# A change to a kernel

A Trainium2 kernel in raw Bass. Each change is traced through the code before it is run; then its result is given, and at the end why.

## The inputs

The reference program's inputs, by name, type and shape:

~~~text
x: float32 [1250, 512]
src: int32 [20000]
dst: int32 [20000]
edge_attr_4: float32 [20000, 4]
edge_attr_8: float32 [20000, 8]
L0_gnn_Wq: float32 [512, 512]
L0_gnn_Wk: float32 [512, 512]
L0_gnn_Wv: float32 [512, 512]
L0_gnn_Wo: float32 [512, 512]
L0_gnn_ln1_g: float32 [512]
L0_gnn_ln1_b: float32 [512]
L0_gnn_ln2_g: float32 [512]
L0_gnn_ln2_b: float32 [512]
L0_gnn_W1: float32 [512, 256]
L0_gnn_b1: float32 [256]
L0_gnn_W2: float32 [256, 512]
L0_gnn_b2: float32 [512]
L0_ffn_gate_w: float32 [8, 512]
L0_ffn_gate_b: float32 [8]
L0_ffn_w1: float32 [8, 512, 2048]
L0_ffn_b1: float32 [8, 2048]
L0_ffn_w2: float32 [8, 2048, 512]
L0_ffn_b2: float32 [8, 512]
L1_gnn_W_up0: float32 [128, 128]
L1_gnn_W_up1: float32 [128, 128]
L1_gnn_W_mlp1: float32 [8, 64]
L1_gnn_W_mlp2: float32 [64, 64]
L1_gnn_W_mlp3: float32 [64, 64]
L1_gnn_W_mlp4: float32 [64, 512]
L1_gnn_W_out0: float32 [256, 128]
L1_gnn_W_out1: float32 [256, 128]
L1_ffn_Wr_sp: float32 [512, 8]
L1_ffn_br_sp: float32 [8]
L1_ffn_Wr_fq: float32 [512, 8]
L1_ffn_br_fq: float32 [8]
L1_ffn_Ws1: float32 [512, 256]
L1_ffn_bs1: float32 [256]
L1_ffn_Ws2: float32 [256, 512]
L1_ffn_bs2: float32 [512]
L1_ffn_W1_sp: float32 [8, 512, 256]
L1_ffn_b1_sp: float32 [8, 256]
L1_ffn_W2_sp: float32 [8, 256, 512]
L1_ffn_b2_sp: float32 [8, 512]
L1_ffn_W1_fq: float32 [8, 512, 256]
L1_ffn_b1_fq: float32 [8, 256]
L1_ffn_W2_fq: float32 [8, 256, 512]
L1_ffn_b2_fq: float32 [8, 512]
~~~

## The kernel

This version passes the check below. Parts that the changes do not touch are left out, as marked.

~~~python
import math
from contextlib import ExitStack
import concourse.bass as bass
from concourse import mybir
F32 = mybir.dt.float32
F16 = mybir.dt.float16
F32R = mybir.dt.float32r
I32 = mybir.dt.int32
U32 = mybir.dt.uint32
ALU = mybir.AluOpType
ACT = mybir.ActivationFunctionType
X_AXIS = mybir.AxisListType.X
NODES, DIM, EDGES = 1250, 512, 20000
P = 125
TILES = NODES // P
# ... lines 16 to 21 stand in the diff
ETAIL = EDGES - EMAIN * LANES
ECOLS = EMAIN + 1
# ... lines 24 to 35 left out
CHUNKS = [(0, 512), (512, 512), (1024, NODES - 1024)]
# ... lines 37 to 42 left out
TILE_PARTS = ((0, P // 8 * 8), (P // 8 * 8, P))
# ... lines 44 to 50 left out
MUL = 128
class Chain:
    def __init__(self, engine, done):
        self.engine, self.done, self.n = engine, done, 0
    def __call__(self, instruction):
        instruction.then_inc(self.done, 1)
        self.n += 1
        self.engine.wait_ge(self.done, self.n)
def gnn_moe_gnn_moe(nc, I, out):
# ... lines 60 to 64 left out
    def tile_in(stack, side="left"):
        return lambda name, shape, dt=F32: stack.enter_context(nc.sbuf_tensor(fresh(name), shape, dt, side=side))
    def bank_in(stack):
        return lambda name, shape, dt=F32: stack.enter_context(nc.psum_tensor(fresh(name), shape, dt))
    finished = []
    def sems_in(stack):
        def allocate(*names):
            handles = [nc.alloc_semaphore(name=fresh(n)) for n in names]
            stack.callback(finished.extend, handles)
            return handles
        return allocate
    def recycle():
        nc.clear_and_free_semaphores(finished)
        finished.clear()
        nc.all_engine_barrier()
    def row(ap):
        return ap.rearrange("(a n) -> a n", a=1)
    def dram(name, shape, dt=F32):
        return nc.dram_tensor(name, shape, dt, kind="Internal").ap()
    rec_dram = dram("rec_dram", (SLOTS, REC))
# ... lines 85 to 90 stand in the diff
    yout1 = {b: dram("yout1_" + b, (ROWS1, DIM)) for b in BANKS}
    with top:
        sb = tile_in(top)
        X = sb("X", [P, TILES, DIM])
        FT = sb("FT", [128, KC, NODES])
        ident = sb("ident", [128, 128])
        ones = sb("ones", [128, 128])
# ... lines 98 to 103 stand in the diff
        low = sb("low", [128, GROUPS])
        def front(KT, V, turnI, spotI, endI):
            with ExitStack() as st:
                sb, pb = tile_in(st), bank_in(st)
# ... lines 108 to 113 left out
                stats_done, root_done, applied, turned, turned_moved = sems_in(st)(
                    "ln_stats", "ln_root", "ln_applied", "x_turned", "turned_moved")
# ... lines 116 to 121 stand in the diff
                dstF, dst16, posF = sb("dstF", [LANES, ECOLS]), sb("dst16", [LANES, ECOLS], F16), sb("posF", [LANES, ECOLS])
                slotI, tileI = sb("slotI", [LANES, ECOLS], I32), sb("tileI", [LANES, ECOLS], I32)
# ... lines 124 to 126 left out
                EDGE_PARTS = [(0, 8), (8, 48), (48, ECOLS)]
# ... lines 128 to 132 left out
                def flat_part(tile, part):
                    c0, c1 = EDGE_PARTS[part]
                    return tile[:, BLOCKS * c0:BLOCKS * c1]
                def part_of(tile, part):
                    c0, c1 = EDGE_PARTS[part]
                    return flat_part(tile, part).rearrange("p (b c) -> p b c", c=c1 - c0)
                gI, start = sb("gI", [LANES, BLOCKS], I32), sb("start", [LANES, BLOCKS])
                numbers = sb("numbers", [LANES, GROUPS])
                odd, even = sb("odd", [LANES, GROUPS]), sb("even", [LANES, GROUPS])
                fill = sb("fill", [LANES, ETILES // FILLS, REC])
# ... lines 143 to 151 stand in the diff
                QK = 2 * KC * len(CHUNKS)
                def main_part(ap):
# ... lines 154 to 156 left out
                with nc.Block() as block:
                    @block.sync
                    def _(sp):
# ... lines 160 to 172 left out
                        x_rows = I["x"].rearrange("(t p) d -> p t d", p=P)
                        sp.dma_start(X[0:120], x_rows[0:120]).then_inc(x_in, 16)
# ... lines 175 to 186 stand in the diff
                        nc.gpsimd.memset(dstI[:, EMAIN:], -1)
                        nc.gpsimd.memset(a4[:, EMAIN, :], 0.0)
                        nc.gpsimd.memset(a8[:, EMAIN, :], 0.0).then_inc(blanked, 1)
                        nc.gpsimd.memset(again[:], 1.0).then_inc(again_ready, 1)
                        nc.gpsimd.memset(ident[:], 0.0)
# ... lines 192 to 215 left out
                        for c in range(ECOLS):
# ... lines 217 to 222 left out
                            if c > PACED and jobs_due > len(jobs) * (c - 1 - PACED) // (ECOLS - PACED):
                                pool.wait_ge(done, jobs_due)
# ... lines 225 to 233 left out
                    def _(dve):
# ... lines 235 to 284 left out
                        for part, (c0, c1) in enumerate(EDGE_PARTS):
# ... lines 286 to 298 left out
                            dve.sem_inc(pos_ready, 1)
# ... lines 300 to 317 left out
                        for m in range(KC * len(CHUNKS)):
                            n = KC * len(CHUNKS) + m
                            _, j, c0, cn = jobs[n]
                            dve.wait_ge(upper_moved, 2 * (m + 1))
                            for half in range(2):
                                mine, others = slice(DK * half, DK * (half + 1)), slice(DK * (1 - half), DK * (2 - half))
# ... lines 324 to 329 stand in the diff
                        pe.wait_ge(halves_ready, 1)
                        pe.wait_ge(hots_ready, len(EDGE_PARTS))
                        chunks = [(part, c, min(WIDE, c1 - c0 - c)) for part, (c0, c1) in enumerate(EDGE_PARTS) for c in range(0, c1 - c0, WIDE)]
# ... lines 333 to 339 left out
                        for t in range(TILES):
                            pe.wait_ge(applied, t + 1)
# ... lines 342 to 346 left out
                            last.then_inc(turned, 1)
                        pe.wait_ge(turned_moved, TILES)
                        for n, (which, j, c0, cn) in enumerate(jobs):
                            if n in (0, QK // 2, QK):
                                pe.wait_ge(w_in[which], 16)
                            if n >= 8:
                                pe.wait_ge(moved, min(n - 7, QK))
                            if n >= QK + 8:
                                pe.wait_ge(v_moved, n - 7 - QK)
                            for k in range(KC):
                                if which < 2:
                                    last = nc.tensor.matmul(ps[:, n % 8, 0:cn], W[which][:, k, 128 * j:128 * (j + 1)],
                                                            HT[:, k, c0:c0 + cn], start=k == 0, stop=k == KC - 1)
                                else:
# ... lines 361 to 366 stand in the diff
                        nc.scalar.activation(recs[:, :, 4:8], a4[:], ACT.Copy).then_inc(recs_ready, 1)
                        nc.scalar.activation(recs[:, :, 8:16], a8[:], ACT.Copy).then_inc(recs_ready, 1)
                        act.wait_ge(stats_done, 1)
                        nc.scalar.activation(root[:], mv[:, :, 1], ACT.Sqrt, bias=tiny[:P, :]).then_inc(root_done, 1)
                        for t in range(TILES):
                            act.wait_ge(turned, t + 1)
                            nc.scalar.activation(HT[:, :, P * t:P * (t + 1)],
                                                 ps[:, t % 4, 0:KC * P].rearrange("p (k c) -> p k c", k=KC),
                                                 ACT.Copy).then_inc(turned_moved, 1)
                        for n, (which, j, c0, cn) in enumerate(jobs):
                            act.wait_ge(done, n + 1)
                            if which == 0:
                                if j >= 2 and c0 == 0:
                                    act.wait_ge(q_stored[j % 2], 32 * (j // 2))
                                nc.scalar.activation(QT[:, j % 2, c0:c0 + cn], ps[:, n % 8, 0:cn], ACT.Copy,
                                                     scale=1.0 / math.sqrt(DK)).then_inc(moved, 1)
                            elif which == 1:
                                for half in range(2):
                                    mine = slice(DK * half, DK * (half + 1))
                                    nc.scalar.activation(KT[mine, 2 * j + half, c0:c0 + cn], ps[mine, n % 8, 0:cn], ACT.Copy
# ... lines 387 to 392 stand in the diff
                stats_done, root_done, steps, params, applied = sems_in(st)(
# ... lines 394 to 400 left out
                with nc.Block() as block:
# ... lines 402 to 411 left out
                    def _(dve):
# ... lines 413 to 421 left out
                        if gain is None:
                            for t in range(TILES):
                                nc.vector.tensor_scalar(dst[:, t, :], src[:, t, :], mv[:, t, 0:1], rstd[:, t:t + 1],
                                                        ALU.subtract, ALU.mult).then_inc(applied, 1)
                        else:
                            dve.wait_ge(params, 32)
                            for t in range(TILES):
                                step(nc.vector.scalar_tensor_tensor(out=dst[:, t, :], in0=src[:, t, :], scalar=mv[:, t, 0:1],
                                                                    in1=gainB[:], op0=ALU.subtract, op1=ALU.mult))
                                nc.vector.scalar_tensor_tensor(out=dst[:, t, :], in0=dst[:, t, :], scalar=rstd[:, t:t + 1],
                                                               in1=shiftB[:], op0=ALU.mult, op1=ALU.add).then_inc(applied, 1)
                        if add_to is not None:
                            for t in range(TILES):
                                dve.wait_ge(applied, t + 1)
                                nc.vector.tensor_tensor(add_to[:, t, :], dst[:, t, :], add_to[:, t, :], ALU.add)
                    @block.scalar
                    def _(act):
                        act.wait_ge(stats_done, 1)
                        nc.scalar.activation(root[:], mv[:, :, 1], ACT.Sqrt, bias=tiny[:P, :]).then_inc(root_done, 1)
                        if act_part is not None:
                            act_part(act)
        def turning(stack, src, dst, chunks, ready=None):
            chunks = chunks or [lambda t, k=k: src[:, t, 128 * k:128 * (k + 1)] for k in range(KC)]
            ps = bank_in(stack)("ps", [128, 4, 512])
            turned, moved = sems_in(stack)("turned", "moved")
            n = len(chunks)
            def pe_part(pe):
                for t in range(TILES):
                    if ready is not None:
                        pe.wait_ge(ready, t + 1)
                    if t >= 4:
                        pe.wait_ge(moved, t - 3)
                    for k in range(n):
                        last = nc.tensor.transpose(ps[:, t % 4, P * k:P * (k + 1)], chunks[k](t), ident[:P, :P])
                    last.then_inc(turned, 1)
            def act_part(act):
                for t in range(TILES):
                    act.wait_ge(turned, t + 1)
                    nc.scalar.activation(dst[:, :, P * t:P * (t + 1)],
                                         ps[:, t % 4, 0:n * P].rearrange("p (k c) -> p k c", k=n),
                                         ACT.Copy).then_inc(moved, 1)
            return pe_part, act_part
        def query_tiles(stack):
            sb = tile_in(stack)
            QF = sb("QF", [128, HEADS, P])
            QS = [sb(f"QS{par}", [128, 2, HEADS, 128], F32R) for par in range(2)]
            q_loaded, upper_ready, tiles_scored, tick = sems_in(stack)("q_loaded", "q_upper_ready", "tiles_scored", "query_tick")
            q_split = sems_in(stack)("q_split0", "q_split1")
            def stage(sp, i):
                if not isinstance(i, int) or i > 0:
# ... lines 472 to 478 stand in the diff
                    pool.wait_ge(tiles_scored, i - 1)
                    pool.sem_inc(tick, 1)
                nc.gpsimd.tensor_copy(QS[par][:, 0, :, 0:P], QF[:]).then_inc(upper_ready, 1)
                pool.wait_ge(upper_ready, 2 * i + 1)
                nc.gpsimd.tensor_tensor(QS[par][:, 1, :, 0:P], QF[:], QS[par][:, 0, :, 0:P].bitcast(F32),
                                        ALU.subtract).then_inc(upper_ready, 1)
                pool.wait_ge(upper_ready, 2 * i + 2)
                pool.sem_inc(q_split[par], 1)
# ... lines 487 to 513 left out
        def count_edges(masks, stage, split, turnI, spotI, endI):
# ... lines 515 to 517 left out
            SET = 4
            AHEAD, SETS = CRING // SET, GROUPS // SET
            EARLY_ROUNDS = 4
            with ExitStack() as st:
                sb, pb = tile_in(st), bank_in(st)
                RECS = sb("recs_in", [128, ETILES, REC])
                PARTS_OF_RECS = ((0, SET * AHEAD * EARLY_ROUNDS), (SET * AHEAD * EARLY_ROUNDS, ETILES))
# ... lines 525 to 535 left out
                ps = pb("ps", [128, REGIONS * REGION])
# ... lines 537 to 542 left out
                with nc.Block() as block:
# ... lines 544 to 551 left out
                    def _(pool):
# ... lines 553 to 557 left out
                        def grant(g, k):
                            turn = pool.value_load(turnI[0:1, bass.ds(SET * g + SET, 1)], min_val=1, max_val=BLOCKS)
# ... lines 560 to 564 left out
                    def _(dve):
                        step = Chain(dve, steps)
                        nc.vector.memset(ps[:], 0.0).then_inc(cleared, 1)
                        def keys(part):
                            c0, c1 = PARTS_OF_RECS[part]
# ... lines 570 to 597 left out
                    def _(pe):
                        pe.wait_ge(cleared, 1)
                        pe.sem_inc(counted, CRING)
# ... lines 601 to 612 left out
                    def _(act):
                        act.wait_ge(numbered, 1)
                        act.sem_inc(evicted, REGIONS)
                        for b in range(BLOCKS):
                            i, half = b // 2, b % 2
# ... lines 618 to 624 left out
                            for odd in range(2):
                                nc.scalar.activation(masks(i)[HALFB * half:HALFB * half + rows, odd:NODES:2],
                                                     ps[HALFB * odd:HALFB * odd + rows, first:first + HALFN], ACT.Ln,
                                                     bias=least[HALFB * odd:HALFB * odd + rows, :], scale=4.0).then_inc(logged, 1)
                            if b + REGIONS < BLOCKS:
                                act.wait_ge(logged, 2 * (b + 1))
                                nc.scalar.activation(ps[:, first:first + HALFN], zeros[:, 0:1].to_broadcast([128, HALFN]),
                                                     ACT.Copy).then_inc(evicted, 1)
        def attend(KT, V, masks, T, QS, tiles_scored, q_split, stage, split, load_params):
            with ExitStack() as st:
                sb, pb = tile_in(st), bank_in(st)
                scored, masked, shifted, probs_ready, turned, copied, valued, inverse, normed, tick = sems_in(st)(
# ... lines 637 to 649 stand in the diff
                        for h in range(HEADS):
                            after = 2 * HEADS - 1 - (HEADS * par + h) if last else 2
                            earlier = HEADS * par + h if first else 3
                            step(r, par, h, earlier, after)
                def pairs_before(r, par, h):
                    return HEADS * r + PAIRS * par + (h - 1) // 2 if h % 2 else HEADS * r + PAIRS * par + (h - 2) // 2
                with nc.Block() as block:
# ... lines 657 to 675 stand in the diff
                    def _(pe):
                        def scores(par, h, pairs):
                            if h == 0:
                                pe.wait_ge(q_split[par], pairs)
                            for c0, cn in CHUNKS:
                                for part in range(2):
                                    last = nc.tensor.matmul(score_ps[:P, c0:c0 + cn], QS[par][:, part, h, 0:P],
                                                            KT[:, h, c0:c0 + cn], start=part == 0, stop=part == 1)
                            last.then_inc(scored, 1)
# ... lines 685 to 694 stand in the diff
                            for s in range(TILES // 2 * part, TILES // 2 * (part + 1)):
                                for half in range(2):
                                    last = nc.tensor.matmul(out_ps[DK * half:DK * (half + 1), par, P * q:P * (q + 1)],
                                                            V[:, s, DK * (2 * q + half):DK * (2 * q + half + 1)],
                                                            PT[:, (2 * q + half) % 4, s, :],
# ... lines 700 to 702 left out
                        def spread_inverse(par, tiles):
                            pe.wait_ge(inverse, 3 * tiles)
                            for q in range(PAIRS):
                                last = nc.tensor.transpose(out_ps[:, 1 - par, P * q:P * (q + 1)],
                                                           rz_wide[:, 2 * q:2 * q + 2, :].rearrange("p h c -> p (h c)"),
                                                           ident[:P, :P])
                            last.then_inc(spread, 1)
# ... lines 710 to 719 stand in the diff
                                if h == 2:
                                    pe.wait_ge(normed, i + 1)
                                values(par if h >= 2 else 1 - par, (h // 2 - 1) % PAIRS, h % 2)
                                if h == 1:
                                    spread_inverse(1 - par, i)
# ... lines 725 to 739 stand in the diff
                        for part in range(2):
                            values(1, PAIRS - 1, part)
                        spread_inverse(1, TILES)
                    @block.vector
                    def _(dve):
                        def deepen(i):
                            nc.vector.scalar_tensor_tensor(out=masks(i), in0=masks(i), scalar=2.5e28, in1=masks(i),
                                                           op0=ALU.mult, op1=ALU.min).then_inc(deepened, 1)
# ... lines 748 to 757 stand in the diff
                            nc.vector.tensor_scalar(mx[:, par, h:h + 1], mx[:, par, h:h + 1], -1.0, None,
                                                    ALU.mult).then_inc(shifted, 1)
                        def copy(n, h):
                            dve.wait_ge(turned, 2 * n + 1)
# ... lines 762 to 764 left out
                        def normalise(i, par):
                            dve.wait_ge(spread, i + 1)
                            dve.wait_ge(lifted, i + 1)
                            dve.sem_inc(tick, 1)
                            nc.vector.tensor_tensor(T[:, :, P * i:P * (i + 1)], T[:, :, P * i:P * (i + 1)],
                                                    out_ps[:, 1 - par, 0:PAIRS * P].rearrange("p (q c) -> p q c", q=PAIRS),
                                                    ALU.mult).then_inc(normed, 1)
                        def step(r, par, h, earlier, after):
# ... lines 773 to 779 stand in the diff
                                normalise(i - 1, 1 - par)
                            if after >= 1:
# ... lines 782 to 786 left out
                            if h == HEADS - 1:
                                dve.wait_ge(probs_ready, n + 1)
                                nc.vector.reciprocal(rz[:], z[:, par, :]).then_inc(inverse, 1)
                                nc.vector.tensor_scalar(has[:], mx[:, par, h:h + 1], 1e20, None, ALU.is_lt).then_inc(inverse, 1)
# ... lines 791 to 797 left out
                        for r in range(TILES // 2):
                            two_tiles(r, step, r == 0, r == TILES // 2 - 1)
                        normalise(TILES - 1, 1)
                    @block.scalar
# ... lines 802 to 808 stand in the diff
                            nc.scalar.activation(PT[:, h % 4, HALF:TILES, :],
                                                 turn_ps[:P, HALF * 128:TILES * 128].rearrange("p (s c) -> p s c", c=128)[:, :, 0:P],
                                                 ACT.Copy).then_inc(copied, 1)
                        def lift(i, par):
                            act.wait_ge(valued, PAIRS * (i + 1))
                            nc.scalar.activation(T[:, :, bass.ds(i * P, P)],
                                                 out_ps[:, par, 0:PAIRS * P].rearrange("p (q c) -> p q c", q=PAIRS),
                                                 ACT.Copy).then_inc(lifted, 1)
                        def step(r, par, h, earlier, after):
# ... lines 818 to 820 left out
                            if after >= 2:
                                ahead = (HEADS * par + h + 2) // HEADS
# ... lines 823 to 826 left out
                                copy(n + 1, h + 1)
                        exp(0, 0, 0)
# ... lines 829 to 835 stand in the diff
        def dense(N, probs, best, bestI, params, edge_work, sync_work, pool_work):
            turn_edges, lift_edges, edges_turned, edges_lifted = edge_work
            wide = [P, TILES, EXPERTS]
            CHOICE_PARTS = ((0, TILES),)
            with ExitStack() as st:
# ... lines 841 to 860 left out
                mx, zs, lg = sb("mx", [P, TILES]), sb("zs", [P, TILES]), sb("lg", wide)
                mix_ps, turn_ps, hid_ps = pb("mix_ps", [128, 2, 512]), pb("turn1_ps", [128, 512]), pb("hid_ps", [128, 512])
                y_ps, turn3_ps, gate_ps = pb("y_ps", [128, 512]), pb("turn3_ps", [128, 512]), pb("gate_ps", [128, 512])
                with nc.Block() as block:
# ... lines 865 to 969 left out
                    def _(act):
                        def sqrt(which, t, have, done):
                            act.wait_ge(have, t + 1)
                            nc.scalar.activation(root[:, which, t % 2:t % 2 + 1], mv[:, which, t % 2, 1:2], ACT.Sqrt,
                                                 bias=tiny[:P, :]).then_inc(done, 1)
# ... lines 975 to 980 left out
                        def relu(t):
# ... lines 982 to 984 left out
                            for m in range(2):
                                nc.scalar.activation(hT[:, t % 2, m, :], hid_ps[:, P * m:P * (m + 1)], ACT.Relu,
                                                     bias=bT[:, m:m + 1]).then_inc(relued, 1)
                        def apply3(t):
                            act.wait_ge(scaled3, t + 1)
                            nc.scalar.activation(N[:, t, :], X[:, t, :], ACT.Identity, scale=rstd[:, 2, t % 2:t % 2 + 1],
                                                 bias=shift3[:, t % 2:t % 2 + 1]).then_inc(normed3, 1)
# ... lines 992 to 1115 left out
        def edge_inputs(stack):
            sb = tile_in(stack)
            RECS = sb("RECS_mlp", [128, ETILES, REC])
            W1b, W2b, W3b = sb("W1b", [128, 4, 128]), sb("W2b", [128, 128]), sb("W3b", [128, 128])
            blank, loaded = sems_in(stack)("mlp_blank", "mlp_loaded")
            done = sems_in(stack)("layer_done0", "layer_done1")
# ... lines 1122 to 1128 left out
            def load(sp):
                sp.dma_start(RECS[:], rec_dram.rearrange("(p c) w -> p c w", p=128)).then_inc(loaded, 16)
                sp.wait_ge(blank, 1)
                for tile in range(8):
                    half = tile % 2
# ... lines 1134 to 1155 left out
        def edge_layers(stack, inputs, banks):
            RECS, W, done, out, fT, h1 = inputs
# ... lines 1158 to 1221 left out
                (zeroed,) = sems_in(st)("zeroed")
# ... lines 1223 to 1492 left out
                        def turn(r, b):
                            e = 2 * r + b
                            pe.wait_ge(x_loaded[b], 32 * (r + 1))
                            for c in range(2):
                                if not (isinstance(r, int) and e == 0):
                                    pe.wait_ge(back_moved, 2 * (e - 1) + c + 1)
                                for k in range(KC):
                                    last = nc.tensor.transpose(turn_ps[:, c, HALF0 * k:HALF0 * (k + 1)],
                                                               xe[b][:, c, 128 * k:128 * (k + 1)], ident[:HALF0, :HALF0])
                                last.then_inc(x_turned, 1)
# ... lines 1503 to 1617 left out
                def turn(t):
                    pe.wait_ge(normed, t + 1)
                    if t >= 1:
                        pe.wait_ge(moved, t)
                    chunks = [N[:, t % 2, 0:MUL]] + [N[:, t % 2, MUL + m:DIM:3] for m in range(3)]
                    for k in range(4):
                        last = nc.tensor.transpose(turn_ps[:, P * k:P * (k + 1)], chunks[k], ident[:P, :P])
                    last.then_inc(turned, 1)
# ... lines 1626 to 1692 left out
        def messages(MSG, picks):
# ... lines 1694 to 1698 left out
            with ExitStack() as st:
                sb, pb = tile_in(st), bank_in(st)
                RECS = sb("RECS", [128, ETILES, REC])
# ... lines 1702 to 1920 left out
                mx, zs, first_of = sb("mx", [P, 2 * TILES]), sb("zs", [P, 2 * TILES]), sb("first_of", [P, 2 * TILES])
# ... lines 1922 to 2219 left out
        def experts1(expertI, first, space, N_rows, slots_of_second, biases, picks, result):
# ... lines 2221 to 2224 left out
            with ExitStack() as st:
# ... lines 2226 to 2247 left out
                turn_ps, hid_ps = pb("turn_ps", [128, 2, 512]), pb("hid_ps", [128, 2, 512])
                back_ps, y_ps = pb("back_ps", [128, 2, 512]), pb("y_ps", [128, 2, 512])
                with nc.Block() as block:
# ... lines 2251 to 2253 left out
                    def _(sp):
# ... lines 2255 to 2261 left out
                        for n in range(N + 3):
# ... lines 2263 to 2270 left out
                            turn = (n - 3) // 2
# ... lines 2272 to 2310 left out
                    def _(pe):
                        def turn(n):
                            pe.wait_ge(rows_in[n % RING], 16 * (n // RING + 1))
                            if n >= 2:
                                pe.wait_ge(x_moved, n - 1)
                            for k in range(KC):
                                last = nc.tensor.transpose(turn_ps[:, n % 2, 128 * k:128 * (k + 1)],
                                                           xe[n % RING][:, 128 * k:128 * (k + 1)], ident[:])
                            last.then_inc(x_turned, 1)
                        def up(n):
                            W, _, loaded = resident[n // TT1]
# ... lines 2322 to 2340 left out
                        def down(n):
                            W = resident[n // TT1][1]
# ... lines 2343 to 2362 left out
                    def _(act):
                        def x_back(n):
# ... lines 2365 to 2370 left out
                        for s in range(N + 1):
                            if s + 1 < N:
                                x_back(s + 1)
                            if s >= 1:
# ... lines 2375 to 2377 left out
                                nc.scalar.activation(hidT[:, (s - 1) % 2], back_ps[:, (s - 1) % 2, 0:FF1].rearrange(
                                    "p (m n) -> p m n", m=FC), ACT.Copy).then_inc(hid_moved, 1)
# ... lines 2380 to 2383 left out
                    def _(dve):
                        def add(bank, t, rows):
                            nc.vector.scalar_tensor_tensor(out=X[:, t, :], in0=rows, scalar=picks[bank][2](t),
                                                           in1=X[:, t, :], op0=ALU.mult, op1=ALU.add).then_inc(added, 1)
# ... lines 2388 to 2412 left out
        first_params = ExitStack()
        with ExitStack() as attention:
            sb1 = tile_in(attention)
            KT, V = sb1("KT", [128, HEADS, NODES], F32R), sb1("V", [P, TILES, DIM])
# ... lines 2417 to 2422 stand in the diff
                return early_masks[:P, i, :] if i < EARLY else late_masks[:, i - EARLY, :]
            *params, load_params = dense_params(first_params, early_masks)
            QS, tiles_scored, q_split, stage, split = query_tiles(attention)
            count_edges(masks, stage, split, turnI, spotI, endI)
# ... lines 2427 to 2477 left out
~~~

## The check

Each version is built for the chip and then run in the instruction-level simulator with its race detector on. The run must end, and the outputs must be finite and agree with the reference within bounds. A version can fail by a data race, a semaphore race, a deadlock, NaN or inf, wrong values, a read of memory that it has not written, or a refusal by the build. The simulator fills memory that was never written with NaN and refuses most reads of bytes that still belong to an earlier tile.

## Change 1, to the kernel above

~~~diff
--- before.py
+++ after.py
@@ -16,6 +16,7 @@
 KC = DIM // 128
 HEADS, DK = 8, 64
 EARLY = 6
+RAW = 4
 LANES, EPP = 128, 1
 HALFB, BLOCKS, REGIONS, REGION, CRING = 64, 2 * TILES, 4, 1024, 12
 EMAIN = EDGES // LANES
@@ -85,6 +86,8 @@
     h3_dram = dram("h3_dram", (128, 512 * ECHUNKS))
     q_dram = dram("q_dram", (DK, HEADS, NODES))
     up_dram = dram("up_dram", (NODES, DIM))
+    raw_dram = dram("raw_dram", (RAW * HEADS, P, NODES))
+    x_dram = dram("x_dram", (P, TILES, DIM))
     xin0 = dram("xin0", (EXPERTS * ROWS0 + 2 * NODES, DIM))
     yout0 = dram("yout0", (EXPERTS * ROWS0, DIM))
     xin1 = {b: dram("xin1_" + b, (ROWS1, DIM)) for b in BANKS}
@@ -98,6 +101,8 @@
         before = sb("before", [128, 128])
         earlier = sb("earlier", [128, 128])
         zeros = sb("zeros", [128, DIM])
+        SLOT = TILES * DIM // 4
+        in_x = [X[:].rearrange("p t d -> p (t d)")[:, SLOT * u:SLOT * u + NODES] for u in range(4)]
         count = sb("count", [128, 128])
         tiny = sb("tiny", [128, 1])
         blockI = sb("blockI", [128, GROUPS + 1], I32)
@@ -116,6 +121,10 @@
                 done, moved, upper_moved, v_moved = sems_in(st)(
                     "product_done", "product_moved", "upper_moved", "values_moved")
                 q_stored = sems_in(st)("queries_stored0", "queries_stored1")
+                x_stored, upper_split, q_split, raw_scored = sems_in(st)("x_stored", "upper_split", "queries_split", "raw_scored")
+                q_back = sems_in(st)("queries_back0", "queries_back1")
+                raw_moved = sems_in(st)("raw_moved_by_act", "raw_moved_by_dve")
+                raw_stored = sems_in(st)(*[f"raw_stored{u}" for u in range(4)])
                 srcI, dstI = sb("srcI", [LANES, ECOLS], I32), sb("dstI", [LANES, ECOLS], I32)
                 a4, a8 = sb("a4", [LANES, ECOLS, 4]), sb("a8", [LANES, ECOLS, 8])
                 pos, recs = sb("pos", [LANES, ECOLS], I32), sb("recs", [LANES, ECOLS, REC])
@@ -143,9 +152,13 @@
                 stats, mv = sb("stats", [P, TILES, 6]), sb("mv", [P, TILES, 2])
                 root, rstd = sb("root", [P, TILES]), sb("rstd", [P, TILES])
                 HT, QT = FT, sb("QT", [128, 2, NODES])
-                W = [sb(f"Wqkv{i}", [128, KC, DIM]) for i in range(3)]
+                with ExitStack() as projecting:
+                    W = [tile_in(projecting)(f"Wqkv{i}", [128, KC, DIM]) for i in range(3)]
+                QS = [sb(f"QS{u}", [128, 2, HEADS, P], F32R) for u in range(2)]
                 ps = pb("ps", [128, 8, 512])
                 TOTALS = (6, 7)
+                raw_ps = [ps[:P, 3 * r:3 * r + 3, :].rearrange("p b n -> p (b n)") for r in range(2)]
+                QF = [QT[:].rearrange("p j n -> p (j n)")[:, HEADS * P * u:HEADS * P * (u + 1)] for u in range(2)]
                 PACED = 2 * BATCH
                 jobs = [(which, j, c0, cn) for which in range(2) for j in range(KC) for c0, cn in CHUNKS]
                 jobs += [(2, t, 0, DIM) for t in range(TILES)]
@@ -175,12 +188,28 @@
                         sp.dma_start(X[120:P], x_rows[120:P]).then_inc(x_in, 16)
                         for i, name in enumerate(("L0_gnn_Wq", "L0_gnn_Wk", "L0_gnn_Wv")):
                             sp.dma_start(W[i][:], I[name].rearrange("(k p) n -> p k n", p=128)).then_inc(w_in[i], 16)
+                        sp.wait_ge(applied, TILES)
+                        for p0, p1 in TILE_PARTS:
+                            sp.dma_start(x_dram[p0:p1], X[p0:p1]).then_inc(x_stored, 16)
                         for j in range(KC):
                             sp.wait_ge(moved, (j + 1) * len(CHUNKS))
                             for half in range(2):
                                 sp.dma_start(q_dram[:, 2 * j + half, :], QT[DK * half:DK * (half + 1), j % 2, :]).then_inc(q_stored[j % 2], 16)
                         for b in range(2):
                             sp.wait_ge(q_stored[b], 16 * KC)
+                        for i in range(RAW):
+                            if i >= 2:
+                                sp.wait_ge(q_split, i - 1)
+                            for half in range(2):
+                                sp.dma_start(QF[i % 2][DK * half:DK * (half + 1)].rearrange("p (h c) -> p h c", h=HEADS),
+                                             q_dram[:, :, P * i:P * (i + 1)]).then_inc(q_back[i % 2], 16)
+                        for n in range(RAW * HEADS):
+                            sp.wait_ge(raw_moved[n % 2], n // 2 + 1)
+                            for p0, p1 in TILE_PARTS:
+                                sp.dma_start(raw_dram[n, p0:p1, :], in_x[n % 4][p0:p1]).then_inc(raw_stored[n % 4], 16)
+                        sp.wait_ge(x_stored, 32)
+                        for u in range(4):
+                            sp.wait_ge(raw_stored[u], 32 * RAW * HEADS // 4)
                     @block.gpsimd
                     def _(pool):
                         nc.gpsimd.memset(srcI[:, EMAIN:], 0)
@@ -324,6 +353,19 @@
                                 last = nc.vector.tensor_tensor(KT[others, 2 * j + half, c0:c0 + cn], ps[mine, n % 8, 0:cn],
                                                                KT[mine, 2 * j + half, c0:c0 + cn].bitcast(F32), ALU.subtract)
                             last.then_inc(moved, 1)
+                        def split_lower(i):
+                            dve.wait_ge(upper_split, i + 1)
+                            nc.vector.tensor_tensor(QS[i % 2][:, 1], QF[i % 2].rearrange("p (h c) -> p h c", h=HEADS),
+                                                    QS[i % 2][:, 0].bitcast(F32), ALU.subtract).then_inc(q_split, 1)
+                        split_lower(0)
+                        split_lower(1)
+                        for n in range(1, RAW * HEADS, 2):
+                            dve.wait_ge(raw_scored, n + 1)
+                            if n >= 4:
+                                dve.wait_ge(raw_stored[n % 4], 32 * (n // 4))
+                            nc.vector.tensor_copy(in_x[n % 4], raw_ps[1][:, 0:NODES]).then_inc(raw_moved[1], 1)
+                            if n % HEADS == 1 and 2 <= n // HEADS + 1 < RAW:
+                                split_lower(n // HEADS + 1)
                     @block.tensor
                     def _(pe):
                         pe.wait_ge(consts, 2)
@@ -361,6 +403,19 @@
                                     last = nc.tensor.matmul(ps[:P, n % 8, :], HT[:, k, P * j:P * (j + 1)],
                                                             W[2][:, k, :], start=k == 0, stop=k == KC - 1)
                             last.then_inc(done, 1)
+                        pe.wait_ge(moved, QK)
+                        pe.wait_ge(v_moved, TILES)
+                        for n in range(RAW * HEADS):
+                            i, h = n // HEADS, n % HEADS
+                            if h == 0:
+                                pe.wait_ge(q_split, i + 1)
+                            if n >= 2:
+                                pe.wait_ge(raw_moved[n % 2], n // 2)
+                            for c0, cn in CHUNKS:
+                                for part in range(2):
+                                    last = nc.tensor.matmul(raw_ps[n % 2][:, c0:c0 + cn], QS[i % 2][:, part, h, :],
+                                                            KT[:, h, c0:c0 + cn], start=part == 0, stop=part == 1)
+                            last.then_inc(raw_scored, 1)
                     @block.scalar
                     def _(act):
                         act.wait_ge(attr_in, 64)
@@ -387,6 +442,23 @@
                                                          ).then_inc(upper_moved, 1)
                             else:
                                 nc.scalar.activation(V[:, j, :], ps[:P, n % 8, :], ACT.Copy).then_inc(v_moved, 1)
+                        def split_upper(i):
+                            act.wait_ge(q_back[i % 2], 32 * (i // 2 + 1))
+                            act.wait_ge(done, QK)
+                            if i >= 2:
+                                act.wait_ge(raw_scored, HEADS * (i - 1))
+                            nc.scalar.activation(QS[i % 2][:, 0], QF[i % 2].rearrange("p (h c) -> p h c", h=HEADS), ACT.Copy
+                                                 ).then_inc(upper_split, 1)
+                        split_upper(0)
+                        split_upper(1)
+                        act.wait_ge(x_stored, 32)
+                        for n in range(0, RAW * HEADS, 2):
+                            act.wait_ge(raw_scored, n + 1)
+                            if n >= 4:
+                                act.wait_ge(raw_stored[n % 4], 32 * (n // 4))
+                            nc.scalar.activation(in_x[n % 4], raw_ps[0][:, 0:NODES], ACT.Copy).then_inc(raw_moved[0], 1)
+                            if n % HEADS == 0 and 2 <= n // HEADS + 1 < RAW:
+                                split_upper(n // HEADS + 1)
         def layer_norm(src, dst, gain=None, shift=None, add_to=None, turned_to=None, chunks=None, pool_work=None):
             with ExitStack() as st:
                 sb = tile_in(st)
@@ -472,7 +544,7 @@
                     sp.wait_ge(upper_ready, 2 * i)
                     sp.sem_inc(tick, 1)
                 for half in range(2):
-                    sp.dma_start(QF[DK * half:DK * (half + 1)], q_dram[:, :, bass.ds(i * P, P)]).then_inc(q_loaded, 16)
+                    sp.dma_start(QF[DK * half:DK * (half + 1)], q_dram[:, :, bass.ds((i + RAW) * P, P)]).then_inc(q_loaded, 16)
             def split(pool, i, par):
                 pool.wait_ge(q_loaded, 32 * (i + 1))
                 if not isinstance(i, int):
@@ -637,13 +709,17 @@
                     "scored", "masked", "shifted", "probs_ready", "probs_turned", "turned_copied",
                     "pair_valued", "inverse_steps", "tile_normed", "tick")
                 spread, lifted, deepened = sems_in(st)("inverse_spread", "values_lifted", "mask_deepened")
-                (zeroed,) = sems_in(st)("rows_zeroed")
+                zeroed, x_back = sems_in(st)("rows_zeroed", "x_back")
+                raw_in = sems_in(st)(*[f"raw_in{u}" for u in range(4)])
+                RAWS = RAW * HEADS
                 S = sb("S", [P, 2, NODES])
                 PT = sb("PT", [P, 4, TILES, P])
                 mx, z, rz = sb("mx", [P, 2, HEADS]), sb("z", [P, 2, HEADS]), sb("rz", [P, HEADS])
                 rz_wide, has = sb("rz_wide", [P, HEADS, DK]), sb("has", [P, 1])
                 score_ps, turn_ps, out_ps = pb("score_ps", [128, 1536]), pb("turn_ps", [128, 1536]), pb("out_ps", [128, 2, 512])
                 HALF = 4
+                def scores_of(n, h):
+                    return in_x[n % 4] if isinstance(n, int) and n < RAWS else S[:, h % 2, :]
                 PAIRS = HEADS // 2
                 def two_tiles(r, step, first, last):
                     for par in range(2):
@@ -657,19 +733,28 @@
                     @block.sync
                     def _(sp):
                         stage(sp, 1)
+                        for n in range(RAWS):
+                            if n >= 4:
+                                sp.wait_ge(turned, 2 * (n - 3))
+                            for p0, p1 in TILE_PARTS:
+                                sp.dma_start(in_x[n % 4][p0:p1], raw_dram[n, p0:p1, :]).then_inc(raw_in[n % 4], 16)
+                        sp.wait_ge(turned, 2 * RAWS)
+                        for p0, p1 in TILE_PARTS:
+                            sp.dma_start(X[p0:p1], x_dram[p0:p1]).then_inc(x_back, 16)
                         zeros_in = fill_zeros(sp, xin0[0:EXPERTS * ROWS0, :], zeroed)
                         for bank in BANKS:
                             zeros_in += fill_zeros(sp, xin1[bank], zeroed)
-                        with sp.Fori(1, TILES // 2) as r:
+                        with sp.Fori(1, (TILES - RAW) // 2) as r:
                             for par in range(2):
                                 stage(sp, 2 * r + par)
                         sp.wait_ge(masked, HEADS * EARLY)
                         load_params(sp)
                         sp.wait_ge(zeroed, zeros_in)
+                        sp.wait_ge(x_back, 32)
                     @block.gpsimd
                     def _(pool):
                         split(pool, 1, 1)
-                        with pool.Fori(1, TILES // 2) as r:
+                        with pool.Fori(1, (TILES - RAW) // 2) as r:
                             for par in range(2):
                                 split(pool, 2 * r + par, par)
                     @block.tensor
@@ -685,10 +770,10 @@
                             if h == HEADS - 1:
                                 pe.wait_ge(scored, HEADS * (2 * pairs - 1 + par))
                                 pe.sem_inc(tiles_scored, 1)
-                        def turn(h):
+                        def turn(n, h):
+                            of = scores_of(n, h)
                             for s in range(TILES):
-                                last = nc.tensor.transpose(turn_ps[:P, 128 * s:128 * s + P],
-                                                           S[:, h % 2, P * s:P * (s + 1)], ident[:P, :P])
+                                last = nc.tensor.transpose(turn_ps[:P, 128 * s:128 * s + P], of[:, P * s:P * (s + 1)], ident[:P, :P])
                                 if s in (HALF - 1, TILES - 1):
                                     last.then_inc(turned, 1)
                         def values(par, q, part):
@@ -710,10 +795,10 @@
                         def step(r, par, h, earlier, after):
                             i = 2 * r + par
                             n = HEADS * i + h
-                            if after >= 2:
+                            if after >= 2 and (not isinstance(n, int) or n + 2 >= RAWS):
                                 pe.wait_ge(masked, n + 2)
                                 ahead = (HEADS * par + h + 2) // HEADS
-                                scores(ahead % 2, (h + 2) % HEADS, r + 1 + ahead // 2)
+                                scores(ahead % 2, (h + 2) % HEADS, r + 1 + ahead // 2 - RAW // 2)
                             if earlier >= 2:
                                 if h % 2 == 0:
                                     pe.wait_ge(copied, 2 * n)
@@ -725,15 +810,14 @@
                             if after >= 1:
                                 pe.wait_ge(copied, 2 * (n + 1))
                                 pe.wait_ge(probs_ready, n + 2)
-                                turn((h + 1) % HEADS)
+                                turn(n + 1, (h + 1) % HEADS)
                         pe.sem_inc(normed, 1)
-                        scores(0, 0, 1)
-                        pe.wait_ge(masked, 1)
-                        scores(0, 1, 1)
                         pe.wait_ge(probs_ready, 1)
-                        turn(0)
+                        turn(0, 0)
                         two_tiles(0, step, True, False)
-                        with pe.Fori(1, TILES // 2 - 1) as r:
+                        for r in range(1, RAW // 2):
+                            two_tiles(r, step, False, False)
+                        with pe.Fori(RAW // 2, TILES // 2 - 1) as r:
                             two_tiles(r, step, False, False)
                         two_tiles(TILES // 2 - 1, step, False, True)
                         pe.wait_ge(copied, 2 * HEADS * TILES)
@@ -748,10 +832,13 @@
                         def mask(n, par, h, pairs):
                             if h == 0:
                                 dve.wait_ge(deepened, 2 * pairs - 1 + par)
-                            dve.wait_ge(scored, n + 1)
-                            dve.sem_inc(tick, 1)
+                            if n < RAWS:
+                                dve.wait_ge(raw_in[n % 4], 32 * (n // 4 + 1))
+                            else:
+                                dve.wait_ge(scored, n - RAWS + 1)
                             nc.vector.tensor_tensor_reduce(
-                                out=S[:, h % 2, :], in0=score_ps[:P, 0:NODES], in1=masks(2 * pairs - 2 + par),
+                                out=scores_of(n, h), in0=scores_of(n, h) if n < RAWS else score_ps[:P, 0:NODES],
+                                in1=masks(2 * pairs - 2 + par),
                                 scale=1.0, scalar=-3e38, op0=ALU.add, op1=ALU.max,
                                 accum_out=mx[:, par, h:h + 1]).then_inc(masked, 1)
                             dve.wait_ge(masked, n + 1)
@@ -773,7 +860,8 @@
                             i = 2 * r + par
                             n = HEADS * i + h
                             if after >= 2:
-                                dve.wait_ge(turned, 2 * (n + 1))
+                                if n >= RAWS:
+                                    dve.wait_ge(turned, 2 * (n + 1))
                                 ahead = (HEADS * par + h + 2) // HEADS
                                 mask(n + 2, ahead % 2, (h + 2) % HEADS, r + 1 + ahead // 2)
                             if h == 1 and earlier >= 2:
@@ -802,7 +890,7 @@
                     def _(act):
                         def exp(n, par, h):
                             act.wait_ge(shifted, n + 1)
-                            nc.scalar.activation(S[:, h % 2, :], S[:, h % 2, :], ACT.Exp, bias=mx[:, par, h:h + 1],
+                            nc.scalar.activation(scores_of(n, h), scores_of(n, h), ACT.Exp, bias=mx[:, par, h:h + 1],
                                                  accum_out=z[:, par, h:h + 1]).then_inc(probs_ready, 1)
                         def copy(n, h):
                             act.wait_ge(turned, 2 * (n + 1))
@@ -829,7 +917,9 @@
                         exp(1, 0, 1)
                         copy(0, 0)
                         two_tiles(0, step, True, False)
-                        with act.Fori(1, TILES // 2 - 1) as r:
+                        for r in range(1, RAW // 2):
+                            two_tiles(r, step, False, False)
+                        with act.Fori(RAW // 2, TILES // 2 - 1) as r:
                             two_tiles(r, step, False, False)
                         two_tiles(TILES // 2 - 1, step, False, True)
                         lift(TILES - 1, 1)
@@ -2417,6 +2507,7 @@
             turnI, spotI = sb1("turnI", [128, GROUPS + 1], I32), sb1("spotI", [128, GROUPS], I32)
             endI = sb1("endI", [128, BLOCKS], I32)
             front(KT, V, turnI, spotI, endI)
+            recycle()
             early_masks = tile_in(first_params, side="right")("early_masks", [128, EARLY, NODES])
             late_masks = sb1("late_masks", [P, TILES - EARLY, NODES])
             def masks(i):
~~~

### Trace

1. Hunks in diff order.
- `RAW = 4`; new DRAM `raw_dram` (32, 125, 1250) and `x_dram` (125, 10, 512).
- `in_x`: four 1250-column views of X, at 1280-column spacing.
- Front gets semaphores `x_stored, upper_split, q_split, raw_scored, q_back[2], raw_moved[2], raw_stored[4]`.
- `W` is allocated in a closed inner stack, then `QS[2]` after it; `raw_ps` views banks 0-2 and 3-5; `QF` views QT.
- Sync stores X, reloads queries, stores raw scores. Vector makes lower splits and odd copies, PE 32 score groups, Scalar upper splits and even copies.
- Query staging is offset by RAW tiles.
- Attend: `raw_in[4]`, `x_back`, `scores_of`; reload of raw scores and X; PE, Vector and Scalar peel r = 1; loop bounds shrink.
- `recycle()` follows `front`.

2. QS over W. One W tile is 4·512·4 = 8192 B per partition; one QS is 2·8·125·4 = 8000 B. If QS takes the released space, two QS cover 16000 B, which lies inside W[0] and W[1] (16384 B); W[2] is untouched. Can QS be written while W[0] or W[1] is still read? `act.wait_ge(done, QK)` with QK = 24 covers all Q and K products. The Vector half follows `upper_split`, so it inherits that order. Every QS byte that PE reads is written by `split_upper` and `split_lower` first. Use of W handles after their stack closes rests on the allocator, which is not printed.

3. QF over QT. Two views of 1000 columns lie inside 2500. Sync waits 64 on each `q_stored`, which is two j times two halves times 16, so all QT reads and `q_dram` writes have landed before the reload. For i = 2, `sp.wait_ge(q_split, 1)` follows both readers of QF[0]; i = 3 waits 2. `q_back` is awaited at 32 and 64, both full counts.

4. PSUM in front. Raw chunks go to banks 0,1,2 or 3,4,5, each at most 512 wide. PE first waits `moved` 24 and `v_moved` 10, so earlier readers are finished. Group 2 waits `raw_moved[0]` ≥ 1, group 3 `raw_moved[1]` ≥ 1, group 31 `raw_moved[1]` ≥ 15. Scalar touches only banks 0-2 and Vector only 3-5 in this phase. No bank meets two engines unordered.

5. QS reuse. Scalar at n = 8 calls `split_upper(2)`, which waits `raw_scored` 8: tile 0 has been consumed. Vector at n = 9 calls `split_lower(2)`; PE needs `q_split` 3 only at n = 16. At n = 16 and 17 the pair serves i = 3. This neither overwrites early nor cycles.

6. X slots in front. X is being read by `sp.dma_start(x_dram[p0:p1], X[p0:p1]).then_inc(x_stored, 16)`. Who keeps the first writers of in_x behind that read? Scalar has `act.wait_ge(x_stored, 32)` just before n = 0. Vector's loop has `dve.wait_ge(raw_scored, n + 1)` and, only for n ≥ 4, `raw_stored`. There is no `x_stored` wait, and the name is new, so no unprinted old line can hold one.

7. Can Vector's n = 1 inherit the order? It waits `raw_scored` ≥ 2. After its `moved` and `v_moved` waits, PE groups 0 and 1 need only `q_split` ≥ 1, since `raw_moved` is awaited from n = 2. `q_split` 1 follows `upper_split` 1. `split_upper(0)` and `split_upper(1)` both stand before Scalar's `x_stored` wait. They follow `q_back` and `done`. Thus no semaphore path from `x_stored` reaches Vector's write of in_x[1], X columns 1280 to 2529.

8. Does Sync's queue supply the order instead? The X store is issued before the query stores and reloads. The Trainium skill's DMA page says completion is not FIFO per issuing engine, and that the author's ordering is the completion semaphore. It also says that on one engine's queue a later descriptor's completion implies earlier ones finished reading. A 120-row store uses 15 engines and 64-row query stores use 16, so on silicon the source reads are probably over when `q_stored` is full. That is a hardware fact about queues; nothing in the kernel's semaphores states it, and a detector working from semaphores would find the pair unordered.

9. Later slots. For n = 3, PE has already passed group 2, which needs `raw_moved[0]` ≥ 1, issued after Scalar's `x_stored` wait; so n = 3 is ordered. For n = 4 onwards `raw_stored[n % 4]` at 32·(n // 4) frees each slot. Only n = 1 is exposed.

10. End of front. Sync waits all four `raw_stored` at 256 (8 stores of 32) and `x_stored` 32. The final `q_back` counts are awaited by Scalar. For the new semaphores the clear in `recycle()` has no outstanding increments; older ones are not all visible.

11. Attend loads. For n = 4, Sync waits `turned` 2, which is index 0's transpose, the last reader of that slot. For n = 31 it waits 56. X returns after `turned` 64, so all slots are spent, and `x_back` 32 is awaited.

12. Counts. Staging in Fori(1, 3) gives tiles 2..5, plus 0 and 1: six tiles for 4..9. PE at n = 30 calls scores(0, 0, 1); `pairs` there is 1 + 1 + 1 − 2 = 1. At r = 4 `pairs` reaches 3. Vector's mask(32) waits `scored` 1. All agree.

13. S and mx. mask(32) and mask(33) write S for the first time, so dropping the `turned` wait at n = 30, 31 is harmless. mask(34), called at n = 32, waits `turned` 66. For mx, raw mask n follows `raw_in`, which from n = 4 follows the transpose of n − 4, after its exp; the reuse distance is 16.

14. Deadlock in attend? Sync stops at `turned` 64 before staging tile 2. PE reaches it in step n = 30 needing only query tile 0, whose staging does not sit behind that stop in the printed lines; stage(sp, 1) is issued before that stop too. Register-valued n selects S in Fori(2, 4), where n ≥ 32. No cycle appears.

15. Weighing. One access has no ordering line: Vector's first odd copy into X against the X-to-`x_dram` DMA. Scalar has the wait, Vector does not, and no chain supplies it. The remaining doubts are allocator reuse and whether queue order is credited by the detector. A data race is the forecast.

Verdict before the run: it fails with a data race (chance of passing: 30 in 100).

### Result

The version passed the check.

## Why change 1 passed

A near version failed with a semaphore race:

~~~text
SemaphoreRace: Activation (I-1628) waits for semaphore $130 queries_back >= 32, which can be met by SP (I-88) (incremented it to 16), SP (I-89) (incremented it to 32) and also by SP (I-90) (incremented it to 48), SP (I-91) (incremented it to 64): on hardware the wait may pass after either.
~~~

From that version to this one:

~~~diff
--- before.py
+++ after.py
@@ -122,6 +122,6 @@
                     "product_done", "product_moved", "upper_moved", "values_moved")
                 q_stored = sems_in(st)("queries_stored0", "queries_stored1")
-                x_stored, q_back, upper_split, q_split, raw_scored = sems_in(st)(
-                    "x_stored", "queries_back", "upper_split", "queries_split", "raw_scored")
+                x_stored, upper_split, q_split, raw_scored = sems_in(st)("x_stored", "upper_split", "queries_split", "raw_scored")
+                q_back = sems_in(st)("queries_back0", "queries_back1")
                 raw_moved = sems_in(st)("raw_moved_by_act", "raw_moved_by_dve")
                 raw_stored = sems_in(st)(*[f"raw_stored{u}" for u in range(4)])
@@ -203,5 +203,5 @@
                             for half in range(2):
                                 sp.dma_start(QF[i % 2][DK * half:DK * (half + 1)].rearrange("p (h c) -> p h c", h=HEADS),
-                                             q_dram[:, :, P * i:P * (i + 1)]).then_inc(q_back, 16)
+                                             q_dram[:, :, P * i:P * (i + 1)]).then_inc(q_back[i % 2], 16)
                         for n in range(RAW * HEADS):
                             sp.wait_ge(raw_moved[n % 2], n // 2 + 1)
@@ -444,5 +444,5 @@
                                 nc.scalar.activation(V[:, j, :], ps[:P, n % 8, :], ACT.Copy).then_inc(v_moved, 1)
                         def split_upper(i):
-                            act.wait_ge(q_back, 32 * (i + 1))
+                            act.wait_ge(q_back[i % 2], 32 * (i // 2 + 1))
                             act.wait_ge(done, QK)
                             if i >= 2:
~~~

The nearest break was the reload's semaphore. Sync issues the query loads for i = 0 and i = 1 with no wait between, two halves each, so all four are in flight together. In the near version they share `q_back`. The message shows SP I-88 to I-91 raising it to 16, 32, 48 and 64, while Activation I-1628 waits for 32, which either pair's increments can meet.

The rule is in the message, and the Trainium skill's DMA page agrees: where in-flight DMAs share a semaphore, a wait for less than their joint total can pass before the earlier ones have landed, since a later one's engine completions fill the count. The two halves of one pair may share it, because they are awaited together at their joint total.

Here `.then_inc(q_back[i % 2], 16)` gives each pair its own. The i = 2 loads reuse `q_back[0]` only after `sp.wait_ge(q_split, i - 1)`. That count follows `upper_split`, hence Scalar's passed wait for 32; i = 3 is gated likewise at 2. Each 32 therefore has one meaning.

Vector's n = 1 write into `in_x` has no `x_stored` wait. Queue order covers it: the X store precedes the query stores on SP, and the full `q_stored` counts gate the reloads. The DMA page says a later descriptor's completion on one engine's queue means earlier ones have finished reading. That the simulator credits this is likely; no message says so.

On a chip. No chip run of this version is shown, and a pass in the simulator leaves that open.

The trace in hindsight. Step 8 went wrong. It had the deciding rule, that "a later descriptor's completion implies earlier ones finished reading", then set it aside because "a detector working from semaphores would find the pair unordered". That detector was assumed, not shown. The 64-partition query stores spread over all 16 engines, so full `q_stored` counts cover every engine that the X store used. The conflict is a write after that DMA's read, which is exactly the half the rule guarantees. From `sp.wait_ge(q_stored[b], 16 * KC)` the chain runs through the reload, `q_back`, `upper_split` and `q_split` to `raw_scored`. Step 7 is right that no path starts at `x_stored`; step 9's "Only n = 1 is exposed" and step 15's conclusion that nothing orders the write are false.

Step 3 called 32 and 64 "full counts" without asking which loads could produce them. The `q_split` gates it quoted would have answered that.

Step 1 lists Vector among the engines that peel r = 1. Only PE and Scalar do: Vector's loop was already `for r in range(TILES // 2):`, and the diff leaves it alone. Nothing in the verdict rested on this.

To carry over. When DMAs that can be in flight together increment one semaphore, check that each wait value can be met by only one set of them. Before calling a write over a DMA's source unordered, check whether a later DMA on the same queue, using all the same engines, is fully awaited first; that covers the earlier reads.
